# A change to a kernel

A Trainium2 kernel in Tile for eight cores. Each change is traced through the code before it is run; then its result is given, and at the end why.

## The inputs

From the reference program:

~~~python
kernel_name = 'mk_decoder_preln_d1_seqx_r8_921ffb'
~~~

The reference program's inputs, by name, type and shape, before any split over the cores:

~~~text
x: bfloat16 [16, 256, 128]
ctx_1024: bfloat16 [16, 1601, 128]
L0_attn_Wq: bfloat16 [128, 128]
L0_attn_bq: bfloat16 [128]
L0_attn_Wk: bfloat16 [128, 128]
L0_attn_bk: bfloat16 [128]
L0_attn_Wv: bfloat16 [128, 128]
L0_attn_bv: bfloat16 [128]
L0_attn_Wo: bfloat16 [128, 128]
L0_attn_bo: bfloat16 [128]
L0_xattn_prefix_k: bfloat16 [10, 128]
L0_xattn_prefix_v: bfloat16 [10, 128]
L0_ffn_wg: bfloat16 [64, 128]
L0_ffn_shared_w1: bfloat16 [768, 128]
L0_ffn_shared_w2: bfloat16 [128, 384]
L0_ffn_expert_w1: bfloat16 [64, 768, 128]
L0_ffn_expert_w2: bfloat16 [64, 128, 384]
~~~

## The kernel

This version passes the check below.

~~~python
from contextlib import ExitStack
import numpy as np
import ml_dtypes
from concourse import mybir
import concourse.bass as bass
from concourse.kernels.custom_comms.mesh import (
    tile_mesh_allgather_device,
    tile_mesh_alltoall_device,
)
BF = mybir.dt.bfloat16
F16 = mybir.dt.float16
F32 = mybir.dt.float32
I16 = mybir.dt.int16
I32 = mybir.dt.int32
ALU = mybir.AluOpType
ACT = mybir.ActivationFunctionType
AX = mybir.AxisListType
RG = [list(range(8))]
SHARD = ("core_a", "core_b", "hbm")
CAP = 160
def input_shard_spec():
    return {
        "x": (SHARD, None, None),
        "ctx_1024": (SHARD, None, None),
        "L0_ffn_expert_w1": (SHARD, None, None),
        "L0_ffn_expert_w2": (SHARD, None, None),
    }
def _consts():
    P = np.arange(128)
    ident = np.eye(128)
    upper = (P[:, None] <= P[None, :]).astype(np.float32)
    e, t = P // 32, P % 32
    same = e[:, None] == e[None, :]
    strict = (same & (t[:, None] < t[None, :])).astype(np.float32)
    incl = (same & (t[:, None] <= t[None, :])).astype(np.float32)
    causal = np.where(P[None, :] <= P[:, None], 0.0, -1e30)
    ones = np.ones((128, 128))
    tile128 = (t * 128.0 + 256.0)[:, None]
    cb = np.concatenate([ident, causal, ones, upper, strict, incl, tile128, tile128], 1)
    inv = 1.0 / 10000.0 ** (np.arange(0, 128, 2, dtype=np.float32) / 128)
    fr = np.repeat(np.arange(256, dtype=np.float32)[:, None] * inv[None], 2, -1)
    cos, sin = np.cos(fr).T, np.sin(fr).T
    sin = sin * np.where(P % 2 == 0, -1.0, 1.0)[:, None]
    ch = np.concatenate([cos, sin], 1)
    s = np.tile(P[:, None], (1, 5)).astype(np.float32)
    s[:, 4] = 128 + P % 32
    cf = np.concatenate([s, (e * 160.0)[:, None], (e[:, None] == np.arange(4)[None, :]) * 1.0], 1)
    return cb.astype(ml_dtypes.bfloat16), ch.astype(np.float16), cf.astype(np.float32)
def kernel(tc, ins, outs):
    E = mybir.EngineType
    with tc.manual_schedule(engines={E.DVE, E.PE, E.Activation}):
        _kernel(tc, ins, outs)
def _kernel(tc, ins, outs):
    E = mybir.EngineType
    nc = tc.nc
    out = outs[0]
    g = lambda n: ins["L0_" + n]
    x, ctx = ins["x"], ins["ctx_1024"]
    cb_np, ch_np, cf_np = _consts()
    cb_d = nc.inline_tensor(cb_np, name="cb_const")
    ch_d = nc.inline_tensor(ch_np, name="ch_const")
    cf_d = nc.inline_tensor(cf_np, name="cf_const")
    xall = nc.dram_tensor("xall", [4352, 192], F16)
    nc.scalar.preload_act_table_set("natural_log_exp_and_others")
    pid = nc.vector.partition_id()
    es = ExitStack()
    per = es.enter_context(tc.sbuf_pool(name="per", bufs=1))
    pre_cm = tc.sbuf_pool(name="pre", bufs=1)
    pre = pre_cm.__enter__()
    sp, aq, pq = nc.sync.dma_start, nc.scalar.dma_start, nc.gpsimd.dma_start
    V, S, T = nc.vector, nc.scalar, nc.tensor
    eps = per.tile([128, 1], F32, name="eps")
    scr = per.tile([128, 1], F32, name="scr")
    ident16 = per.tile([128, 128], F16, name="ident16")
    xb = per.tile([128, 2, 2, 128], BF, name="xb")
    ch = per.tile([128, 512], F16, name="ch")
    cb = per.tile([128, cb_np.shape[1]], BF, name="cb")
    cf = per.tile([128, cf_np.shape[1]], F32, name="cf")
    wq = per.tile([128, 4, 128], BF, name="wqkvo")
    wsw = per.tile([128, 2, 128], BF, name="wsw")
    bc = per.tile([128, 8], BF, name="bc")
    bcf = per.tile([128, 4], F32, name="bcf")
    bor = per.tile([1, 128], BF, name="bor")
    zrow = per.tile([1, 192], F16, name="zrow")
    va = [pre.tile([128, 13, 129], BF, name=f"va{b}") for b in range(2)]
    kl = [pre.tile([128, 128], BF, name=f"kl{b}") for b in range(2)]
    wgn = pre.tile([64, 128], BF, name="wgn")
    w1n = per.tile([128, 9, 2, 3, 128], BF, name="w1n")
    w2n = per.tile([128, 9, 384], BF, name="w2n")
    V.memset(eps[:], 1e-5)
    for b in range(2):
        V.memset(va[b][:, :, 128:129], 1.0)
    nc.gpsimd.memset(ident16[:], 0.0)
    nc.gpsimd.affine_select(
        out=ident16[:], in_=ident16[:], compare_op=ALU.not_equal, fill=1.0, base=0, pattern=[[-1, 128]], channel_multiplier=1)
    sp(out=xb[:, 0], in_=x[0, :, :].rearrange("(t p) c -> p t c", p=128))
    aq(out=wq[:, 0, :], in_=g("attn_Wq")[:, :])
    aq(out=wq[:, 1, :], in_=g("attn_Wk")[:, :])
    sp(out=xb[:, 1], in_=x[1, :, :].rearrange("(t p) c -> p t c", p=128))
    col = lambda n: g(n)[:].rearrange("(p o) -> p o", o=1)
    for i, n in enumerate(["attn_bq", "attn_bk"]):
        pq(out=bc[:, i : i + 1], in_=col(n))
        src = g(n)[:].rearrange("(p two) -> two p", two=2)
        dst = bc[:, 2 + i : 3 + i].rearrange("(p two) o -> two p o", two=2)
        for j in range(2):
            pq(out=dst[j], in_=src[1 - j].rearrange("(p o) -> p o", o=1))
    sp(out=ch[:], in_=ch_d[:, :])
    aq(out=wq[:, 2, :], in_=g("attn_Wv")[:, :])
    sp(out=cb[:], in_=cb_d[:, :])
    aq(out=wq[:, 3, :], in_=g("attn_Wo")[:, :])
    pq(out=bc[:, 4:5], in_=col("attn_bv"))
    pq(out=bor[:], in_=g("attn_bo")[:].rearrange("(o p) -> o p", o=1))
    for b in range(2):
        sp(out=va[b][0:65, 12, 0:128], in_=ctx[b, 1536:1601, :])
        sp(out=kl[b][0:65, :], in_=ctx[b, 1536:1601, :])
    for b in range(2):
        sp(out=va[b][:, 0:12, 0:128], in_=ctx[b, 0:1536, :].rearrange("(p j) c -> p j c", j=12))
        pq(out=kl[b][65:75, :], in_=g("xattn_prefix_k")[:, :])
        pq(out=va[b][65:75, 12, 0:128], in_=g("xattn_prefix_v")[:, :])
    sp(out=wgn[:], in_=g("ffn_wg")[:, :])
    sp(out=cf[:], in_=cf_d[:, :])
    sp(out=w1n[:, 8], in_=g("ffn_shared_w1")[:, :].rearrange("(a p f) h -> p a f h", a=2, p=128))
    sp(out=w2n[:, 8], in_=g("ffn_shared_w2")[:, :])
    for e in (0, 2, 4, 6, 1, 3, 5, 7):
        sp(out=w1n[:, e], in_=g("ffn_expert_w1")[e, :, :].rearrange("(a p f) h -> p a f h", a=2, p=128))
        if e == 0:
            sp(out=w2n[:, 0:8], in_=g("ffn_expert_w2")[:, :, :].rearrange("e h f -> h e f"))
    cosT, sinT = ch[:, 0:256], ch[:, 256:512]
    ident, causal, ones, upper, strict, incl = (cb[:, i * 128 : i * 128 + 128] for i in range(6))
    tile128 = cb[:, 768:770]
    s_k = lambda k: cf[:, k : k + 1]
    off160 = cf[:, 5:6]
    sel4 = cf[:, 6:10]
    M = per.tile([128, 2, 129], BF, name="M")
    iota_t = per.tile([128, 4096], I16, name="iota_t")
    iota_j = per.tile([128, 640], I16, name="iota_j")
    nc.gpsimd.memset(zrow[:], 0.0)
    pq(out=xall[128:129, :], in_=zrow[:])
    ps1_cm = tc.psum_pool(name="ps1", bufs=1)
    ps = ps1_cm.__enter__()
    NB = dict(S=3, B=2, C=1, T=2)
    def bk(tag, shape, dt=F32, name="bk"):
        return ps.tile(shape, dt, name=name, tag=tag, bufs=NB[tag])
    class Norm:
        def __init__(self, src, dst, name):
            n = len(src)
            self.src, self.dst, self.n = src, dst, n
            self.st = per.tile([128, n, 6], F32, name=name + "st")
            self.mv = per.tile([128, n, 2], F32, name=name + "mv")
            self.rs = per.tile([128, 2, n], F32, name=name + "rs")
        def stats(self, t):
            V.bn_stats(self.st[:, t, :], self.src[t])
            V.bn_aggr(self.mv[:, t, :], self.st[:, t, :])
        def rstd(self):
            S.activation(self.rs[:, 0, :], self.mv[:, :, 1], ACT.Ln, bias=eps[:])
            S.activation(self.rs[:, 1, :], self.rs[:, 0, :], ACT.Exp, scale=-0.5)
        def apply(self, t):
            V.tensor_scalar(
                out=self.dst[t], in0=self.src[t], scalar1=self.mv[:, t, 0:1], scalar2=self.rs[:, 1, t : t + 1],
                op0=ALU.subtract, op1=ALU.mult)
        def front(self):
            for t in range(self.n):
                V.bn_stats(self.st[:, t, :], self.src[t])
            for t in range(self.n):
                V.bn_aggr(self.mv[:, t, :], self.st[:, t, :])
            self.rstd()
        def back(self):
            for t in range(self.n):
                self.apply(t)
    kT = [pre.tile([128, 13 * 128], BF, name=f"kT{b}") for b in range(2)]
    wT = per.tile([128, 81 * 128], BF, name="wT")
    eidx = [8, 0, 2, 4, 6, 1, 3, 5, 7]
    w1T = lambda e, i: wT[:, (eidx.index(e) * 9 + i) * 128 : (eidx.index(e) * 9 + i + 1) * 128]
    w2T = lambda e, f: w1T(e, 6 + f)
    blocks = []
    for b in range(2):
        for j in range(13):
            if j < 12:
                blocks.append((kT[b], j * 128, va[b][:, j, 0:128], 128))
            else:
                blocks.append((kT[b], j * 128, kl[b][0:75, :], 75))
    for n, e in enumerate(eidx):
        for i in range(9):
            src = w1n[:, e, i // 3, i % 3, :] if i < 6 else w2n[:, e, :].rearrange("h (p f) -> h f p", f=3)[:, i - 6, :]
            blocks.append((wT, (n * 9 + i) * 128, src, 128))
    units = []
    for bl in blocks:
        if units and units[-1][0][0] is bl[0] and len(units[-1]) < 8:
            units[-1].append(bl)
        else:
            units.append([bl])
    pend = []
    def flush(eng):
        if pend:
            dst, o, w, tp = pend.pop()
            if eng is S:
                S.copy(dst[:, o : o + w], tp[:, 0:w])
            else:
                V.tensor_copy(dst[:, o : o + w], tp[:, 0:w])
    def fill(engs, alloc=None):
        for c in engs:
            flush(S if c == "S" else V)
            if units:
                u = units.pop(0)
                tp = alloc("XY"[len(units) % 2], [128, 1024], BF, "tp") if alloc else bk("T", [128, 1024], BF, "tp")
                w = 0
                for dst, o, src, kk in u:
                    T.transpose(tp[:, w : w + kk], src, ident[0:kk, 0:kk])
                    w += kk
                pend.append((u[0][0], u[0][1], w, tp))
    B2 = range(2)
    h1 = pre.tile([128, 4, 128], F16, name="h1")
    l1 = [Norm([xb[:, b, t, :] for t in B2], [h1[:, 2 * b + t, :] for t in B2], f"l1{b}") for b in B2]
    for b in B2:
        l1[b].front()
    d, s = (v.rearrange("p i (c two) -> p i c two", two=2) for v in (wsw[:], wq[:, 0:2, :]))
    S.copy(d[:, :, :, 0], s[:, :, :, 1])
    S.copy(d[:, :, :, 1], s[:, :, :, 0])
    for b in B2:
        l1[b].back()
    V.tensor_copy(bcf[:], bc[:, 0:4])
    hT = pre.tile([128, 512], F16, name="hT")
    for b in B2:
        hp = bk("CB"[b], [128, 256], F16, "hp")
        for t in B2:
            T.transpose(hp[:, t * 128 : (t + 1) * 128], h1[:, 2 * b + t, :], ident16[:])
        S.copy(hT[:, b * 256 : b * 256 + 256], hp[:])
    scale = 1.0 / float(np.sqrt(np.float32(128.0)))
    ra = [pre.tile([128, 2, 256], F16, name=f"ra{b}") for b in B2]
    rb = [pre.tile([128, 2, 256], F16, name=f"rb{b}") for b in B2]
    v = pre.tile([128, 4, 128], F16, name="v")
    pqu, pqs = {}, {}
    def rope_pe(b):
        o = slice(b * 256, b * 256 + 256)
        pqu[b], pqs[b] = bk("S", [128, 2, 256], F32, "pqu"), bk("SB"[b], [128, 2, 256], F32, "pqs")
        for dst, w in ((pqs[b], wsw), (pqu[b], wq)):
            for i in B2:
                T.matmul(dst[:, i, :], w[:, i, :], hT[:, o], start=True, stop=True)
        for i in B2:
            S.activation(ra[b][:, i, :], pqu[b][:, i, :], ACT.Identity, bias=bcf[:, i : i + 1])
    def rope_sin(b, i):
        V.scalar_tensor_tensor(
            out=rb[b][:, i, :], in0=pqs[b][:, i, :], scalar=bcf[:, 2 + i : 3 + i], in1=sinT, op0=ALU.add, op1=ALU.mult)
    def rope_cos(b):
        V.tensor_tensor(out=ra[b][:], in0=ra[b][:], in1=cosT.unsqueeze(1).to_broadcast([128, 2, 256]), op=ALU.mult)
    def rope_add(b):
        V.tensor_tensor(out=ra[b][:], in0=ra[b][:], in1=rb[b][:], op=ALU.add)
    def value():
        pv = bk("T", [128, 4, 128], F32, "pv")
        for t in range(4):
            T.matmul(pv[:, t, :], hT[:, t * 128 : (t + 1) * 128], wq[:, 2, :], start=True, stop=True)
        S.copy(v[:], pv[:])
    rope_pe(0)
    rope_pe(1)
    value()
    nc.gpsimd.tensor_copy(M[:, :, 128], tile128)
    nc.gpsimd.iota(iota_j[:, 0:512], pattern=[[160, 4], [1, 128]], base=0, channel_multiplier=0)
    nc.gpsimd.iota(iota_j[:, 512:640], pattern=[[160, 4], [1, 32]], base=128, channel_multiplier=0)
    for c in range(8):
        nc.gpsimd.iota(iota_t[:, c * 512 : c * 512 + 512], pattern=[[1, 512]], base=256 + c * 512, channel_multiplier=0)
    crow = pre.tile([128, 128], F32, name="crow")
    xc = pre.tile([128, 4, 128], F32, name="xc")
    def const_row():
        cps = bk("C", [128, 128], F32, "cps")
        T.matmul(cps[:], bc[:, 4:5].to_broadcast([128, 128]), wq[:, 3, :], start=True, stop=False)
        T.matmul(cps[:], ones[0:1, :], bor[:], start=False, stop=True)
        S.copy(crow[:], cps[:])
        for t in range(4):
            nc.gpsimd.tensor_tensor(out=xc[:, t, :], in0=xb[:, t // 2, t % 2, :], in1=crow[:], op=ALU.add)
    sums = per.tile([128, 2, 4], F32, name="sums")
    nm = per.tile([128, 2, 4], F32, name="nm")
    pr = [pre.tile([128, 384], F16, name=f"pr{b}") for b in B2]
    pT = [pre.tile([128, 384], F16, name=f"pT{b}") for b in B2]
    oT = [pre.tile([128, 256], F16, name=f"oT{b}") for b in B2]
    x1 = [per.tile([128, 2, 128], F32, name=f"x1_{b}") for b in B2]
    sc = {}
    hq = [pre.tile([128, 2, 128], F16, name=f"hq{b}") for b in B2]
    l2 = [Norm([x1[b][:, t, :] for t in B2], [hq[b][:, t, :] for t in B2], f"l2{b}") for b in B2]
    qT = [pre.tile([128, 256], F16, name=f"qT{b}") for b in B2]
    sls = (slice(0, 128), slice(128, 384))
    def scores(b):
        q, k = ra[b][:, 0, :], ra[b][:, 1, :]
        sc[b] = bk("B", [128, 384], F32, f"sc{b}")
        T.matmul(sc[b][:, 0:128], q[:, 0:128], k[:, 0:128], start=True, stop=False)
        T.matmul(sc[b][:, 0:128], ident, causal, start=False, stop=True)
        T.matmul(sc[b][:, 128:384], q[:, 128:256], k[:], start=True, stop=False)
        T.matmul(sc[b][:, 256:384], ident, causal, start=False, stop=True)
    def soft(b):
        for t, sl in enumerate(sls):
            V.tensor_reduce(out=nm[:, 0, 2 * b + t : 2 * b + t + 1], in_=sc[b][:, sl], axis=AX.X, op=ALU.max)
        V.tensor_scalar(
            out=nm[:, 1, 2 * b : 2 * b + 2], in0=nm[:, 0, 2 * b : 2 * b + 2], scalar1=-scale, scalar2=None, op0=ALU.mult)
        for t, sl in enumerate(sls):
            i = 2 * b + t
            S.activation(
                pr[b][:, sl], sc[b][:, sl], ACT.Exp, bias=nm[:, 1, i : i + 1], scale=scale, accum_out=sums[:, 0, i : i + 1])
    def ptrans(b):
        ptp = bk("S", [128, 384], F16, "ptp")
        for j in range(3):
            T.transpose(ptp[:, j * 128 : (j + 1) * 128], pr[b][:, j * 128 : (j + 1) * 128], ident16[:])
        V.tensor_copy(pT[b][:], ptp[:])
    def pvmul(b):
        op = bk("S", [128, 256], F32, "op")
        T.matmul(op[:], v[:, 2 * b, :], pT[b][:, 0:256], start=True, stop=False)
        T.matmul(op[:, 128:256], v[:, 2 * b + 1, :], pT[b][:, 256:384], start=False, stop=True)
        S.copy(oT[b][:], op[:])
        V.reciprocal(sums[:, 1, 2 * b : 2 * b + 2], sums[:, 0, 2 * b : 2 * b + 2])
    def oproj(b):
        pw = bk("S", [128, 2, 128], F32, "pw")
        for t in B2:
            T.matmul(pw[:, t, :], oT[b][:, t * 128 : (t + 1) * 128], wq[:, 3, :], start=True, stop=True)
        for t in B2:
            V.scalar_tensor_tensor(
                out=x1[b][:, t, :], in0=pw[:, t, :], scalar=sums[:, 1, 2 * b + t : 2 * b + t + 1], in1=xc[:, 2 * b + t, :],
                op0=ALU.mult, op1=ALU.add)
        l2[b].front()
    def query(b):
        l2[b].back()
        hp = bk("CB"[b], [128, 256], F16, "hp2")
        for t in B2:
            T.transpose(hp[:, t * 128 : (t + 1) * 128], hq[b][:, t, :], ident16[:])
        S.copy(qT[b][:], hp[:])
    rope_sin(0, 0)
    rope_sin(0, 1)
    rope_cos(0)
    rope_add(0)
    scores(0)
    fill("S")
    rope_sin(1, 0)
    rope_sin(1, 1)
    soft(0)
    rope_cos(1)
    rope_add(1)
    fill("S")
    scores(1)
    const_row()
    ptrans(0)
    soft(1)
    pvmul(0)
    ptrans(1)
    fill("S")
    oproj(0)
    pvmul(1)
    fill("S")
    query(0)
    oproj(1)
    fill("S")
    x2 = [per.tile([128, 2, 128], F32, name=f"x2_{b}") for b in B2]
    x2h = [per.tile([128, 2, 128], F16, name=f"x2h_{b}") for b in B2]
    dg = pre.tile([128, 4, 128], BF, name="dg")
    mx = per.tile([128, 4, 5], F32, name="mx")
    rd = per.tile([128, 4], F32, name="rd")
    xp = [pre.tile([128, 13, 128], F16, name=f"xp{u}") for u in range(4)]
    qu = lambda u: qT[u // 2][:, (u % 2) * 128 : (u % 2 + 1) * 128]
    po = {}
    sqt = {}
    def sq_pe(u, c):
        n = min(512, 1611 - c * 512)
        sqt[u, c] = bk("S", [128, 512], F32, "sq")
        T.matmul(sqt[u, c][:, 0:n], qu(u), kT[u // 2][:, c * 512 : c * 512 + n], start=True, stop=True)
    def sq_max(u, c):
        V.reduce_max(mx[:, u, c : c + 1], sqt[u, c][:, 0 : min(512, 1611 - c * 512)], axis=AX.X)
    def sq_end(u):
        V.tensor_reduce(out=mx[:, u, 4:5], in_=mx[:, u, 0:4], axis=AX.X, op=ALU.max, negate=True)
        V.tensor_scalar(out=dg[:, u, :], in0=ident, scalar1=mx[:, u, 4:5], scalar2=None, op0=ALU.mult)
    def sq(u, c):
        sq_pe(u, c)
        sq_max(u, c)
        if c == 3:
            sq_end(u)
    def sT(u, gi):
        j0 = gi * 4
        n = min(4, 13 - j0)
        kk = 128 if gi < 3 else 75
        s_ = bk("B", [128, 4, 128], F32, "sT")
        for j in range(j0, j0 + n):
            T.matmul(s_[0:kk, j - j0, :], kT[u // 2][:, j * 128 : j * 128 + kk], qu(u), start=True, stop=False)
            T.matmul(s_[0:kk, j - j0, :], ones[:, 0:kk], dg[:, u, :], start=False, stop=True)
        S.activation(xp[u][0:kk, j0 : j0 + n, :], s_[0:kk, 0:n, :], ACT.Exp)
    def pvx(u, gi):
        if gi == 0:
            po[u] = bk("C", [128, 129], F32, "po")
        j0 = gi * 4
        for j in range(j0, min(j0 + 4, 13)):
            kk = 128 if j < 12 else 75
            T.matmul(po[u][:], xp[u][0:kk, j, :], va[u // 2][0:kk, j, :], start=(j == 0), stop=(j == 12))
    def x2u(u):
        b, t = u // 2, u % 2
        V.reciprocal(rd[:, u : u + 1], po[u][:, 128:129])
        V.scalar_tensor_tensor(
            out=x2[b][:, t, :], in0=po[u][:, 0:128], scalar=rd[:, u : u + 1], in1=x1[b][:, t, :], op0=ALU.mult, op1=ALU.add)
    xs = per.tile([128, 4, 192], F16, name="xs")
    hT3 = per.tile([128, 512], F16, name="hT3")
    mk = per.tile([128, 4, 64], BF, name="mk")
    wgT = per.tile([128, 64], BF, name="wgT")
    x2T = per.tile([128, 512], F16, name="x2T")
    m8 = per.tile([128, 4, 8], F32, name="m8")
    nmx = per.tile([128, 4], F32, name="nmx")
    rep = per.tile([128, 4, 64], F32, name="rep")
    ex = per.tile([128, 4, 64], F32, name="ex")
    e8 = per.tile([128, 4, 8], F32, name="e8")
    den = per.tile([128, 2, 4], F32, name="den")
    l3 = [Norm([x2[b][:, t, :] for t in B2], [xs[:, 2 * b + t, 0:128] for t in B2], f"l3{b}") for b in B2]
    lp = {}
    def gate_pe(b):
        hp = bk("S", [128, 256], F16, "hp3")
        for t in B2:
            T.transpose(hp[:, t * 128 : (t + 1) * 128], xs[:, 2 * b + t, 0:128], ident16[:])
        S.copy(hT3[:, b * 256 : b * 256 + 256], hp[:])
    def gate_lp(b):
        lp[b] = bk("S", [128, 2, 64], F32, "lp")
        for t in B2:
            o = b * 256 + t * 128
            T.matmul(lp[b][:, t, :], hT3[:, o : o + 128], wgT[:], start=True, stop=True)
    def top8(b):
        r = slice(2 * b, 2 * b + 2)
        for t in B2:
            V.max(m8[:, 2 * b + t, :], lp[b][:, t, :])
        for t in B2:
            V.match_replace(rep[:, 2 * b + t, :], m8[:, 2 * b + t, :], lp[b][:, t, :], -3.0e38)
        V.tensor_tensor(out=mk[:, r, :], in0=rep[:, r, :], in1=lp[b][:], op=ALU.is_lt)
        V.tensor_scalar(out=nmx[:, r], in0=m8[:, r, 0], scalar1=-1.0, scalar2=None, op0=ALU.mult)
    def gexp(b):
        for t in B2:
            i = 2 * b + t
            S.activation(e8[:, i, :], m8[:, i, :], ACT.Exp, bias=nmx[:, i : i + 1], accum_out=den[:, 0, i : i + 1])
            S.activation(ex[:, i, :], lp[b][:, t, :], ACT.Exp, bias=nmx[:, i : i + 1])
    def gw(b):
        r = slice(2 * b, 2 * b + 2)
        V.tensor_scalar(out=den[:, 0, r], in0=den[:, 0, r], scalar1=1.1920929e-07, scalar2=None, op0=ALU.max)
        V.reciprocal(den[:, 1, r], den[:, 0, r])
        V.tensor_tensor(out=ex[:, r, :], in0=ex[:, r, :], in1=mk[:, r, :], op=ALU.mult)
        V.tensor_tensor(
            out=xs[:, r, 128:192], in0=ex[:, r, :], in1=den[:, 1, r].unsqueeze(2).to_broadcast([128, 2, 64]), op=ALU.mult)
    xv = xall[256:4352, :].rearrange("(r b t p) c -> b r t p c", r=8, b=2, t=2)
    def publish(b):
        tile_mesh_allgather_device(
            tc, xv[b], xs[:, 2 * b : 2 * b + 2, :], "R p t c -> S R t p c", replica_groups=RG, stream=f"h{b}")
    for c in range(4):
        sq_pe(0, c)
        sq_max(0, c)
        if c == 1:
            query(1)
    sq_end(0)
    for c in range(4):
        sq(1, c)
    fill("S")
    for gi in range(4):
        sT(0, gi)
        sq(2, gi)
    fill("S")
    for gi in range(4):
        sT(1, gi)
        if gi < 2:
            pvx(0, 2 * gi)
            pvx(0, 2 * gi + 1)
        if gi == 1:
            x2u(0)
        sq(3, gi)
    fill("S")
    tpg = bk("T", [128, 64], BF, "tpg")
    T.transpose(tpg[:], wgn[:], ident[0:64, 0:64])
    for gi in range(4):
        sT(2, gi)
        if gi < 2:
            pvx(1, 2 * gi)
            pvx(1, 2 * gi + 1)
        if gi == 1:
            x2u(1)
            l3[0].stats(0)
            l3[0].stats(1)
    l3[0].rstd()
    sT(3, 0)
    S.copy(wgT[:], tpg[:])
    l3[0].back()
    sT(3, 1)
    for gi in range(2):
        pvx(2, gi)
    gate_pe(0)
    sT(3, 2)
    for gi in range(2, 4):
        pvx(2, gi)
    sT(3, 3)
    gate_lp(0)
    x2u(2)
    l3[1].stats(0)
    top8(0)
    for gi in range(4):
        pvx(3, gi)
    gexp(0)
    fill("S")
    x2u(3)
    l3[1].stats(1)
    l3[1].rstd()
    gw(0)
    publish(0)
    l3[1].back()
    fill("S")
    gate_pe(1)
    gate_lp(1)
    fill("S")
    top8(1)
    snd = per.tile([128, 2, 128], BF, name="snd")
    cp = bk("S", [128, 2, 128], F32, "cp")
    for gg in B2:
        lm = mk[:].rearrange("p t (e g) -> p (t e) g", g=2)[:, :, gg]
        T.matmul(cp[:, gg, :], lm, upper, start=True, stop=True)
    V.tensor_copy(snd[:], cp[:])
    with tc.collective(replica_groups=RG, shared_outs=[M[:]], sems=1, stream="m") as cc:
        (recv,) = cc.sems
        inc = 0
        for gg in B2:
            inc += cc.remote_dma_broadcast_einops(
                M[:, gg, 0:128], snd[:, gg, :], remote_sem=recv, rearrange="R (t S e) f -> S (e R t) f", sizes=dict(t=4, e=4))
        cc.wait_inc(recv, inc, acquire=[M[:]])
    gexp(1)
    gw(1)
    publish(1)
    nc.scalar.activation(scr[:], eps[:], ACT.Silu)
    for b in B2:
        nc.gpsimd.tensor_copy(x2h[b][:], x2[b][:])
    fill("SS")
    flush(S)
    ps1_cm.__exit__(None, None, None)
    pre_cm.__exit__(None, None, None)
    ps2 = es.enter_context(tc.psum_pool(name="ps2", bufs=1, reuse_waits="tile"))
    moe = es.enter_context(tc.sbuf_pool(name="moe", bufs=1, reuse_waits="tile"))
    NB2 = dict(Q=4, U=2, X=1, Y=1)
    def b2(tag, shape, dt=F32, name="b2"):
        return ps2.tile(shape, dt, name=name, tag=tag, bufs=NB2[tag])
    gs = moe.tile([128, 3, 512], BF, name="gs")
    rng = moe.tile([128, 2, 2], F32, name="rng")
    H = [moe.tile([128, 2, 640], BF, name=f"H{gg}") for gg in B2]
    idf = moe.tile([128, 10], F32, name="idf")
    idi = moe.tile([128, 10], I32, name="idi")
    wsl = moe.tile([128, 10], F32, name="wsl")
    ST = moe.tile([128, 12, 2, 1024], BF, name="ST")
    xg = moe.tile([128, 10, 192], F16, name="xg")
    XT = [moe.tile([128, 4, 160], F16, name=f"XT{gg}") for gg in B2]
    GT = [moe.tile([128, 3, 4, 160], BF, name=f"GT{gg}") for gg in B2]
    Yw = moe.tile([128, 10, 128], BF, name="Yw")
    sup = {}
    def shared_up(f):
        a, c = b2("U", [128, 512], name="sa"), b2("U", [128, 512], name="sc2")
        T.matmul(c[:], w1T(8, 3 + f), hT3[:], start=True, stop=True)
        T.matmul(a[:], w1T(8, f), hT3[:], start=True, stop=True)
        sl = moe.tile([128, 512], BF, name="sl", bufs=2)
        S.activation(sl[:], c[:], ACT.Silu)
        sup[f] = a, sl
    def shared_mul(f):
        V.tensor_tensor(out=gs[:, f, :], in0=sup[f][0][:], in1=sup[f][1][:], op=ALU.mult)
    bp = b2("Y", [128, 2, 2], name="bp")
    T.matmul(bp[:, 0, :], strict, M[:, :, 127], start=True, stop=True)
    T.matmul(bp[:, 1, :], incl, M[:, :, 127], start=True, stop=True)
    V.tensor_scalar(out=rng[:], in0=bp[:], scalar1=float(CAP), scalar2=off160, op0=ALU.min, op1=ALU.add)
    G = {}
    def masks(gg):
        V.tensor_scalar(out=H[gg][:, 0, :], in0=iota_j[:], scalar1=rng[:, 0, gg : gg + 1], scalar2=None, op0=ALU.is_ge)
        V.tensor_scalar(
            out=H[gg][:, 1, :], in0=iota_j[:], scalar1=rng[:, 1, gg : gg + 1], scalar2=-1.0, op0=ALU.is_ge, op1=ALU.mult)
        V.tensor_scalar(
            out=M[:, gg, 0:128], in0=M[:, gg, 0:128], scalar1=bp[:, 0, gg : gg + 1], scalar2=255.0, op0=ALU.add, op1=ALU.min)
    def gmul(n):
        gg, k = done[n]
        G[n] = b2("Q", [128, 129], name="G")
        for h in B2:
            T.matmul(G[n][:], H[gg][:, h, k * 128 : (k + 1) * 128], M[:, gg, :], start=(h == 0), stop=(h == 1))
    def slots(n):
        gg, k = done[n]
        kk = gg * 5 + k
        jk = moe.tile([128, 128], BF, name="jk", bufs=2)
        V.tensor_scalar(
            out=jk[:], in0=G[n][:, 0:128], scalar1=s_k(k), scalar2=G[n][:, 128:129], op0=ALU.is_le, op1=ALU.add,
            accum_out=idf[:, kk : kk + 1])
        V.tensor_copy(idi[:, kk : kk + 1], idf[:, kk : kk + 1])
        nc.gpsimd.indirect_dma_start(
            xg[:, kk, :], None, xall[:, :], bass.IndirectOffsetOnAxis(ap=idi[:, kk : kk + 1], axis=0))
    stv = iota_t[:].rearrange("p (h c i f) -> p h i c f", h=2, c=4, i=2)
    stx = lambda kk, hi: kk if not hi else 10 + kk // 5
    def onehot(kk, i, hi=0, at=None):
        V.tensor_scalar(
            out=ST[:, stx(kk, hi) if at is None else at, i, :].rearrange("p (c f) -> p c f", c=4), in0=stv[:, hi, i],
            scalar1=idf[:, kk : kk + 1], scalar2=None, op0=ALU.is_equal)
    def weight(n):
        gg, k = done[n]
        kk = gg * 5 + k
        if k < 4:
            V.tensor_copy(wsl[:, kk : kk + 1], xg[:, kk, bass.ds(pid * 8 + (128 + 2 * k + gg), 1)])
        else:
            jw = moe.tile([128, 4], F32, name="jw", bufs=2)
            wv = moe.tile([128, 8], F32, name="wv", bufs=2)
            V.tensor_copy(wv[:], xg[:, kk, bass.ds(pid * 8 + 128, 8)])
            V.scalar_tensor_tensor(
                out=jw[:], in0=wv[:].rearrange("p (k g) -> p k g", g=2)[:, :, gg], scalar=1.0, in1=sel4, op0=ALU.mult, op1=ALU.mult,
                accum_out=wsl[:, kk : kk + 1])
    def xpose(n):
        gg, k = done[n]
        kk = gg * 5 + k
        xq = b2("X", [128, 128], F16, "xq")
        T.transpose(xq[:], xg[:, kk, 0:128], ident16[:])
        if k < 4:
            S.copy(XT[gg][:, k, 0:128], xq[:])
        else:
            S.copy(XT[gg][:, :, 128:160], xq[:].rearrange("p (e s) -> p e s", e=4))
    def up(n):
        gg, k = done[n]
        e = k * 2 + gg
        c, a = b2("U", [128, 3, 160], name="ec"), b2("U", [128, 3, 160], name="ea")
        for f in range(3):
            T.matmul(c[:, f, :], w1T(e, 3 + f), XT[gg][:, k, :], start=True, stop=True)
        for f in range(3):
            T.matmul(a[:, f, :], w1T(e, f), XT[gg][:, k, :], start=True, stop=True)
        sl = moe.tile([128, 3, 160], BF, name="sle", bufs=2)
        S.activation(sl[:], c[:], ACT.Silu)
        V.tensor_tensor(out=GT[gg][:, :, k, :], in0=a[:], in1=sl[:], op=ALU.mult)
    def down(n):
        gg, k = done[n]
        kk = gg * 5 + k
        y = b2("Y", [128, 128], name="y")
        if k < 4:
            for f in range(3):
                T.matmul(y[:], GT[gg][:, f, k, 0:128], w2T(k * 2 + gg, f), start=(f == 0), stop=(f == 2))
        else:
            for kq in range(4):
                for f in range(3):
                    T.matmul(
                        y[32 * kq : 32 * kq + 32, :], GT[gg][:, f, kq, 128:160], w2T(kq * 2 + gg, f),
                        start=(f == 0), stop=(f == 2), tile_position=(0, 32 * kq))
        S.activation(Yw[:, kk, :], y[:], ACT.Copy, scale=wsl[:, kk : kk + 1])
    done = [(0, 4), (0, 0), (0, 1), (0, 2), (0, 3), (1, 4), (1, 0), (1, 1), (1, 2), (1, 3)]
    KK = [gg * 5 + k for gg, k in done]
    accs = {}
    def comb(i, hi, n, start, stop, tag="Q", at=None):
        for h in B2:
            qi = (i, hi, h)
            if start:
                accs[qi] = b2(tag[h % len(tag)], [128, 512], name="acc")
            T.matmul(
                accs[qi][:], Yw[:, KK[n], :], ST[:, stx(KK[n], hi) if at is None else at, i, h * 512 : h * 512 + 512],
                start=start, stop=stop)
    so = [moe.tile([128, 8, 256], BF, name=f"so{i}") for i in B2]
    def evac(i, hi, h, eng):
        dst = so[i][:, 4 * hi + 2 * h : 4 * hi + 2 * h + 2, :].rearrange("p c f -> p (c f)")
        if eng is S:
            S.copy(dst, accs[i, hi, h][:])
        else:
            V.tensor_copy(dst, accs[i, hi, h][:])
    masks(0)
    for n in range(4):
        gmul(n)
    slots(0)
    gmul(4)
    slots(1)
    shared_up(0)
    fill("S", b2)
    slots(2)
    masks(1)
    gmul(5)
    gmul(6)
    slots(3)
    gmul(7)
    slots(4)
    shared_mul(0)
    gmul(8)
    slots(5)
    gmul(9)
    fill("S", b2)
    shared_up(1)
    fill("S", b2)
    slots(6)
    shared_mul(1)
    slots(7)
    slots(8)
    shared_up(2)
    while units or pend:
        fill("S", b2)
    slots(9)
    shared_mul(2)
    for b in B2:
        xt = b2("XY"[b], [128, 256], F16, "xt")
        for t in B2:
            T.transpose(xt[:, t * 128 : (t + 1) * 128], x2h[b][:, t, :], ident16[:])
        S.copy(x2T[:, b * 256 : b * 256 + 256], xt[:])
    fl = moe.tile([128, 2, 4], BF, name="fl")
    fi = moe.tile([1, 9], I32, name="fi")
    V.tensor_scalar(
        out=fl[:], in0=idf[:].rearrange("p (g k) -> p g k", k=5)[:, :, 0:4], scalar1=2303.5, scalar2=None, op0=ALU.is_gt)
    def flags():
        fp_ = b2("Y", [1, 8], name="flp")
        T.matmul(fp_[:], ones[:, 0:1], fl[:].rearrange("p g k -> p (g k)"), start=True, stop=True)
        V.tensor_copy(fi[:, 0:8], fp_[:])
        with nc.allow_low_precision("counts up to 1024"):
            V.tensor_reduce(out=fi[:, 8:9], in_=fp_[:], axis=AX.X, op=ALU.add)
        return nc.values_load(
            fi[0:1, 8:9], engines=[E.PE, E.DVE], min_val=0, max_val=1024, skip_runtime_bounds_check_because="a count")
    order = [1, 2, 3, 4, 0, 6, 7, 8, 9, 5]
    ready, low = [], [[], []]
    def step_down(n):
        weight(n)
        down(n)
        ready.append(n)
    def step_comb(i, n):
        comb(i, 0, n, not low[i], len(low[i]) == 9)
        low[i].append(n)
    def hot(n):
        for i in B2:
            onehot(KK[n], i)
    xpose(0)
    xpose(1)
    hot(1)
    up(1)
    xpose(2)
    flag = flags()
    up(2)
    hot(2)
    xpose(3)
    step_down(1)
    for n in (3, 4, 6, 7, 8, 9):
        up(n)
        hot(n)
        if n == 4:
            xpose(5)
        if n < 9:
            xpose(6 if n == 4 else n + 1)
        old = list(ready)
        ready.clear()
        for m in old:
            step_comb(0, m)
            step_comb(1, m)
        if n == 6:
            step_down(4)
            hot(0)
            step_down(0)
        else:
            step_down(n - 1)
    hot(5)
    for i in B2:
        for n in (0, 5):
            onehot(KK[n], i, 1)
    old = list(ready)
    for m in old:
        step_comb(0, m)
    step_down(9)
    step_down(5)
    for m in old:
        step_comb(1, m)
    comb(0, 1, 0, True, False, "U")
    step_comb(0, 9)
    step_comb(0, 5)
    comb(0, 1, 5, False, True, "U")
    def rare(i):
        with tc.If(flag > 0):
            for n in range(1, 10):
                if n != 5:
                    onehot(KK[n], i, 1, KK[n])
                    comb(i, 1, n, False, True, at=KK[n])
    def finish(i):
        rare(i)
        for hi in B2:
            evac(i, hi, 0, S)
            evac(i, hi, 1, V)
        ri = moe.tile([128, 8, 256], BF, name=f"ri{i}")
        tile_mesh_alltoall_device(tc, ri[:], so[i][:], replica_groups=RG, stream=f"a{i}")
        return ri
    def total(i, ri):
        fo = moe.tile([128, 2, 128], BF, name=f"fo{i}")
        fp = [b2("U", [128, 128], name="fp") for t in B2]
        for t in B2:
            tok = bass.ds(i * 256 + t, 128, step=2)
            for f in range(3):
                T.matmul(fp[t][:], gs[:, f, tok], w2T(8, f), start=(f == 0), stop=False)
            T.matmul(fp[t][:], x2T[:, tok], ident16[:], start=False, stop=False)
        for t in B2:
            for r in range(8):
                T.matmul(fp[t][:], ri[:, r, bass.ds(t, 128, step=2)], ident, start=False, stop=(r == 7))
        S.copy(fo[:, 0, :], fp[0][:])
        V.tensor_copy(fo[:, 1, :], fp[1][:])
        og = moe.tile([128, 8, 256], BF, name=f"og{i}")
        tile_mesh_allgather_device(
            tc, og[:], fo[:].rearrange("p t c -> p (t c)"), "R p f -> S p R f", replica_groups=RG, stream=f"o{i}")
        nc.sync.dma_start(out=out[:, :, :].rearrange("(r b) (p t) c -> b p r (t c)", b=2, t=2)[i], in_=og[:])
    ri0 = finish(0)
    step_comb(1, 9)
    step_comb(1, 5)
    for m in (0, 5):
        comb(1, 1, m, m == 0, m == 5, "XY")
    ri1 = finish(1)
    total(0, ri0)
    total(1, ri1)
    es.close()
~~~

## The check

Each version is built for the chip and then run in the instruction-level simulator with its race detector on. The run must end, and the outputs must be finite and agree with the reference within bounds. A version can fail by a data race, a semaphore race, a deadlock, NaN or inf, wrong values, a read of memory that it has not written, or a refusal by the build. The simulator fills memory that was never written with NaN and refuses most reads of bytes that still belong to an earlier tile. Tile gives a tile its slot at its first write; tiles of one tag take their slots in the order in which the code first writes them, while other ready work may be reordered; a deadlock over slots is found when the kernel is built.

## Change 1, to the kernel above

~~~diff
--- before.py
+++ after.py
@@ -519,7 +519,7 @@
     nc.scalar.activation(scr[:], eps[:], ACT.Silu)
     for b in B2:
         nc.gpsimd.tensor_copy(x2h[b][:], x2[b][:])
-    fill("SS")
+    fill("S")
     flush(S)
     ps1_cm.__exit__(None, None, None)
     pre_cm.__exit__(None, None, None)
@@ -539,16 +539,14 @@
     XT = [moe.tile([128, 4, 160], F16, name=f"XT{gg}") for gg in B2]
     GT = [moe.tile([128, 3, 4, 160], BF, name=f"GT{gg}") for gg in B2]
     Yw = moe.tile([128, 10, 128], BF, name="Yw")
-    sup = {}
+    sa = moe.tile([128, 3, 512], BF, name="sa")
+    sl3 = moe.tile([128, 3, 512], BF, name="sl3")
     def shared_up(f):
-        a, c = b2("U", [128, 512], name="sa"), b2("U", [128, 512], name="sc2")
+        a, c = b2("U", [128, 512], name="pa"), b2("U", [128, 512], name="pc")
         T.matmul(c[:], w1T(8, 3 + f), hT3[:], start=True, stop=True)
         T.matmul(a[:], w1T(8, f), hT3[:], start=True, stop=True)
-        sl = moe.tile([128, 512], BF, name="sl", bufs=2)
-        S.activation(sl[:], c[:], ACT.Silu)
-        sup[f] = a, sl
-    def shared_mul(f):
-        V.tensor_tensor(out=gs[:, f, :], in0=sup[f][0][:], in1=sup[f][1][:], op=ALU.mult)
+        S.activation(sl3[:, f, :], c[:], ACT.Silu)
+        S.copy(sa[:, f, :], a[:])
     bp = b2("Y", [128, 2, 2], name="bp")
     T.matmul(bp[:, 0, :], strict, M[:, :, 127], start=True, stop=True)
     T.matmul(bp[:, 1, :], incl, M[:, :, 127], start=True, stop=True)
@@ -577,8 +575,8 @@
             xg[:, kk, :], None, xall[:, :], bass.IndirectOffsetOnAxis(ap=idi[:, kk : kk + 1], axis=0))
     stv = iota_t[:].rearrange("p (h c i f) -> p h i c f", h=2, c=4, i=2)
     stx = lambda kk, hi: kk if not hi else 10 + kk // 5
-    def onehot(kk, i, hi=0, at=None):
-        V.tensor_scalar(
+    def onehot(kk, i, hi=0, at=None, eng=V):
+        eng.tensor_scalar(
             out=ST[:, stx(kk, hi) if at is None else at, i, :].rearrange("p (c f) -> p c f", c=4), in0=stv[:, hi, i],
             scalar1=idf[:, kk : kk + 1], scalar2=None, op0=ALU.is_equal)
     def weight(n):
@@ -612,6 +610,7 @@
             T.matmul(a[:, f, :], w1T(e, f), XT[gg][:, k, :], start=True, stop=True)
         sl = moe.tile([128, 3, 160], BF, name="sle", bufs=2)
         S.activation(sl[:], c[:], ACT.Silu)
+        weight(n)
         V.tensor_tensor(out=GT[gg][:, :, k, :], in0=a[:], in1=sl[:], op=ALU.mult)
     def down(n):
         gg, k = done[n]
@@ -645,13 +644,14 @@
             S.copy(dst, accs[i, hi, h][:])
         else:
             V.tensor_copy(dst, accs[i, hi, h][:])
+    shared_up(0)
     masks(0)
     for n in range(4):
         gmul(n)
     slots(0)
     gmul(4)
     slots(1)
-    shared_up(0)
+    shared_up(1)
     fill("S", b2)
     slots(2)
     masks(1)
@@ -660,22 +660,19 @@
     slots(3)
     gmul(7)
     slots(4)
-    shared_mul(0)
     gmul(8)
     slots(5)
     gmul(9)
-    fill("S", b2)
-    shared_up(1)
+    shared_up(2)
     fill("S", b2)
     slots(6)
-    shared_mul(1)
     slots(7)
     slots(8)
-    shared_up(2)
+    slots(9)
+    for f in range(3):
+        nc.gpsimd.tensor_tensor(out=gs[:, f, :], in0=sa[:, f, :], in1=sl3[:, f, :], op=ALU.mult)
     while units or pend:
         fill("S", b2)
-    slots(9)
-    shared_mul(2)
     for b in B2:
         xt = b2("XY"[b], [128, 256], F16, "xt")
         for t in B2:
@@ -691,12 +688,12 @@
         V.tensor_copy(fi[:, 0:8], fp_[:])
         with nc.allow_low_precision("counts up to 1024"):
             V.tensor_reduce(out=fi[:, 8:9], in_=fp_[:], axis=AX.X, op=ALU.add)
+    def flag_load():
         return nc.values_load(
             fi[0:1, 8:9], engines=[E.PE, E.DVE], min_val=0, max_val=1024, skip_runtime_bounds_check_because="a count")
     order = [1, 2, 3, 4, 0, 6, 7, 8, 9, 5]
     ready, low = [], [[], []]
     def step_down(n):
-        weight(n)
         down(n)
         ready.append(n)
     def step_comb(i, n):
@@ -710,7 +707,9 @@
     hot(1)
     up(1)
     xpose(2)
-    flag = flags()
+    for n in (0, 5):
+        for i in B2:
+            onehot(KK[n], i, 1, eng=nc.gpsimd)
     up(2)
     hot(2)
     xpose(3)
@@ -720,6 +719,7 @@
         hot(n)
         if n == 4:
             xpose(5)
+            flags()
         if n < 9:
             xpose(6 if n == 4 else n + 1)
         old = list(ready)
@@ -729,25 +729,27 @@
             step_comb(1, m)
         if n == 6:
             step_down(4)
+            weight(0)
             hot(0)
             step_down(0)
         else:
             step_down(n - 1)
+    weight(5)
     hot(5)
-    for i in B2:
-        for n in (0, 5):
-            onehot(KK[n], i, 1)
-    old = list(ready)
-    for m in old:
+    for m in ready:
         step_comb(0, m)
+        step_comb(1, m)
+    flag = flag_load()
     step_down(9)
     step_down(5)
-    for m in old:
-        step_comb(1, m)
-    comb(0, 1, 0, True, False, "U")
-    step_comb(0, 9)
-    step_comb(0, 5)
-    comb(0, 1, 5, False, True, "U")
+    for i in B2:
+        comb(i, 1, 0, True, False, ("UU", "XY")[i])
+    for i in B2:
+        step_comb(i, 9)
+        step_comb(i, 5)
+        for h in B2:
+            evac(i, 0, h, (S, V)[h])
+        comb(i, 1, 5, False, True)
     def rare(i):
         with tc.If(flag > 0):
             for n in range(1, 10):
@@ -756,9 +758,8 @@
                     comb(i, 1, n, False, True, at=KK[n])
     def finish(i):
         rare(i)
-        for hi in B2:
-            evac(i, hi, 0, S)
-            evac(i, hi, 1, V)
+        evac(i, 1, 0, S)
+        evac(i, 1, 1, V)
         ri = moe.tile([128, 8, 256], BF, name=f"ri{i}")
         tile_mesh_alltoall_device(tc, ri[:], so[i][:], replica_groups=RG, stream=f"a{i}")
         return ri
@@ -780,10 +781,6 @@
             tc, og[:], fo[:].rearrange("p t c -> p (t c)"), "R p f -> S p R f", replica_groups=RG, stream=f"o{i}")
         nc.sync.dma_start(out=out[:, :, :].rearrange("(r b) (p t) c -> b p r (t c)", b=2, t=2)[i], in_=og[:])
     ri0 = finish(0)
-    step_comb(1, 9)
-    step_comb(1, 5)
-    for m in (0, 5):
-        comb(1, 1, m, m == 0, m == 5, "XY")
     ri1 = finish(1)
     total(0, ri0)
     total(1, ri1)
~~~

### Trace

1. The diff, hunk by hunk.
 - `fill("SS")` becomes `fill("S")`: one unit of weight transposes moves from `ps1` tag T to `ps2` tags X/Y.
 - `sup`, `sl` and `shared_mul` go; `sa` and `sl3` (`[128, 3, 512]` BF) come. `shared_up` empties both U banks on ScalarE.
 - `onehot` gains `eng`; `weight(n)` moves into `up`.
 - `shared_up(0)` to `(2)` are reissued earlier, `slots(9)` moves ahead of the last fills, and three GpSimd multiplies make `gs`.
 - `flags` splits into `flags` and `flag_load`; `flags()` runs at n == 4.
 - The high one-hots for n = 0 and 5 go to GpSimd. `weight(0)` and `weight(5)` become explicit.
 - The tail is reordered: both high accumulations open early on U/U and X/Y, the low halves are evacuated before `rare`, and `finish` evacuates only hi = 1.

2. Do the fills still cover all of `wT`? The blocks are 13 + 13 + 81, so the units are 8, 5, 8, 5, then ten of 8 and one of 1: 15 in all. Before the last call in `ps1` there are 11 `fill("S")` calls; the new one is the twelfth, and `flush(S)` empties `pend`. Twelve units hold 8 × 8 = 64 `wT` blocks, so expert 8 (blocks 0 to 8), read first by `shared_up(0)`, is long written. Three units remain (8, 8, 1). The two explicit fills take two, and `while units or pend` takes the third and flushes it. Nothing is left unwritten before `up(9)`, which is expert 7.

3. Does the changed parity hit `bp` in bank Y? With three left, the first pop leaves 2, so the tag is X; the second leaves 1, Y; the third leaves 0, X. `bp` is last read by `masks(1)`, which DVE issues after `slots(2)`. `slots(2)` needs G[2], which PE issues in `for n in range(4)`, ahead of every fill. The Y fill comes after `gmul(9)`, when PE has already needed `masks(1)`. The third fill reuses X after the second call's `flush(S)` copied the first. No cycle appears here.

4. Can tag U (two banks) block? In `shared_up` c is written first, then a; ScalarE reads c by `S.activation(sl3[:, f, :], c[:], ACT.Silu)` and a by `S.copy(sa[:, f, :], a[:])`. Neither waits on DVE, so `shared_up(1)` and `(2)` need only earlier ScalarE work. PE meets `shared_up(0)` after the `bp` matmuls and before `gmul(0)`, and its inputs `hT3` and `w1T(8, ..)` are complete. The removed DVE multiply held only the a bank; the copy now reads it.

5. Do the Q slots still turn over? G0 to G3 fill four banks. gmul(4) needs slots(0), gmul(5) slots(1), gmul(6) slots(2), gmul(7) slots(3), gmul(8) slots(4), gmul(9) slots(5). Each `slots` is issued on DVE before its `gmul` in the text, and DVE no longer waits for a shared product. After `slots(9)`, the four Q banks go to `accs[i, 0, h]`. That suspicion ends at `slots(9)`, the last reader of G.

6. Is `gs` sound? `nc.gpsimd.tensor_tensor(out=gs[:, f, :], in0=sa..., in1=sl3...)` has only SBUF operands; the Trainium skill's PSUM page bars GpSimd from PSUM alone, and a is first copied to `sa`. All three f slices of both inputs are written by `shared_up(0..2)` before. `total` reads `gs` on PE with a tracked dependency. Rounding a to BF costs about 2^-9 relative, small beside the BF of `gs`.

7. Are the GpSimd one-hots legal and on time? The operands are `stv[:, hi, i]` (I16, SBUF), `idf` (F32 `[128, 1]`) and `ST` (BF). KK[0] = 4 and KK[5] = 9 give rows 10 and 11. `idf` columns 4 and 9 come from slots(0) and slots(5). Values up to 4351 are exact in fp32. DVE writes other rows of `ST`, and `comb(i, 1, 0, ...)` and `comb(i, 1, 5, ...)` wait on the GpSimd writes. Whether the builder takes `is_equal` on that engine is not printed; the Trainium skill does not say.

8. Does each `down` have its weight? `up` runs for 1, 2, 3, 4, 6, 7, 8, 9, each writing column kk of `wsl`. For n = 0, `weight(0)` stands before `step_down(0)` in the n == 6 trip; for n = 5, `weight(5)` precedes `step_down(5)`. In `up`, DVE runs `weight(n)` before the GT product, and `xg` for that n was already transposed for `XT`. The extra wait is on a finished gather.

9. Flags: `fl` is written after `slots(9)`. At n == 4, `flags()` takes bank Y after y of `step_down(2)`, freed by the ScalarE copy into `Yw`, whose `wsl` came from `up(2)`. The `fi` writes precede `flag_load` on both engines, and `flag` is bound before `rare` uses it. Does `for m in ready` mutate? `step_down(9)` is after the loop, so no.

10. The accumulation counts: the trips leave `low[i]` = 1, 2, 3, 4, 0, 6, 7, and `ready` = [8]. The new loop makes 8 entries. `step_comb(i, 9)` sees 8, no stop; `step_comb(i, 5)` sees 9, stop. So the low sums hold ten contributions for each i, before `evac(i, 0, h, ...)`.

11. The high sums: `comb(0, 1, 0, True, False, "UU")` takes both U banks after `up(9)` is read by ScalarE and DVE. `"XY"` takes X after `xpose(9)`'s copy and Y after y of `step_down(5)`, whose ScalarE reader is issued earlier. Each accumulator is 512 fp32, one whole bank, so a `first_mm` clears no other group's bits, as the Trainium skill's PSUM page states the zero region. `comb(i, 1, 5, False, True)` ignores its default tag since `start` is false.

12. Does early evacuation miss anything that `rare` adds? `rare` calls only `comb(i, 1, ...)`, and overwrites `ST[:, KK[n], i]`, whose low readers for the same i are already issued. `so[i]` rows 0 to 3 are written early, 4 to 7 in `finish`; the alltoall follows both. `total` then needs U, freed by `evac(0, 1, ...)` in `finish(0)`; X and Y stay with i = 1 until `finish(1)`. No later tile wants X or Y.

13. Space: `sa` and `sl3` add 6 KiB and two `sl` buffers of 1 KiB leave, so growth is 4 KiB. A rough sum is 70 KiB for `per` and about 106 KiB for `moe`, some 30 KiB below the 208 KiB limit.

14. Weighing: no fault was found. The riskiest new access is PE reading rows 10 and 11 of `ST` written by GpSimd, closed by `onehot(KK[n], i, 1, eng=nc.gpsimd)` for n = 0 and 5 standing well ahead of their first `comb`. The remaining doubt is a refusal of that GpSimd compare by the builder. The forecast is a pass.

Verdict before the run: it passes the check (chance of passing: 83 in 100).

### Result

The version passed the check.

## Why change 1 passed

A near version deadlocked:

~~~text
concourse.bass_interp.DeadlockException: Deadlock detected!
Tile xt_1024 (needed by I-1025, InstMatmult from kernel.py::677) is waiting for a slot of tag 'Y' of pool 'ps2' (bufs=1); all of that tag's slots are held by tp_984.
If the tiles on a line above must be live at the same time, raise bufs= for their tag or give some of them another tag.
Core 0, ins I-1026, InstMatmult from kernel.py::677 deadlocked waiting for instruction I-1025, InstMatmult from kernel.py::677 to start in instruction I-1026
Core 0, ins I-1027, InstTensorCopy from kernel.py::678 deadlocked waiting for instruction I-1026, InstMatmult from kernel.py::677 to complete in instruction I-1027
[cut]
~~~

From that version to this one:

~~~diff
--- before.py
+++ after.py
@@ -672,4 +672,6 @@
     for f in range(3):
         nc.gpsimd.tensor_tensor(out=gs[:, f, :], in0=sa[:, f, :], in1=sl3[:, f, :], op=ALU.mult)
+    while units or pend:
+        fill("S", b2)
     for b in B2:
         xt = b2("XY"[b], [128, 256], F16, "xt")
@@ -677,6 +679,4 @@
             T.transpose(xt[:, t * 128 : (t + 1) * 128], x2h[b][:, t, :], ident16[:])
         S.copy(x2T[:, b * 256 : b * 256 + 256], xt[:])
-    while units or pend:
-        fill("S", b2)
     fl = moe.tile([128, 2, 4], BF, name="fl")
     fi = moe.tile([1, 9], I32, name="fi")
~~~

The version holds because `while units or pend:` runs before `xt = b2("XY"[b], ...)`. Change 1 makes this order matter. Fifteen units exist and twelve are issued under `ps1`, so three remain. Tags come from `"XY"[len(units) % 2]`, giving X, Y, X. The two explicit `fill("S", b2)` calls issue the first two. The second leaves its tile in Y with its copy still in `pend`. The loop then flushes Y, puts the third unit in X and flushes that, so both tags are free for `xt`.

The near version put the loop after the `xt` block. The message names the result: `xt_1024` waits for tag Y of `ps2` (bufs=1), "held by tp_984". The copy that would release `tp_984` is written after the `xt` copies on ScalarE, whose order is kept by `tc.manual_schedule`. The second of those copies waits for the transposes that need Y. The message itself shows the deciding fact, that `xt_1024` waits while the tag's only slot is held by `tp_984`; Tile releases a slot only after every access to its holder.

In the original kernel thirteen units were issued under `ps1`. Three `ps2` fills took the other two and flushed them, so the loop was idle there. The near version's deadlock gives no program, so nothing reaches a chip.

The trace in hindsight. The forecast was right. One remark is false: step 6 calls the rounding of `a` to BF small beside the BF of `gs`, but each is one rounding to the same format, so the two errors are of like size; the outputs stayed within the bounds all the same. Step 2 decided it: twelve units in `ps1`, three left, and the loop "takes the third and flushes it"; recounted, this holds. Step 3 got the tags X, Y, X right and checked `bp` and the reuse of X. It never followed the second unit's tile in Y to `xt`, which also takes X and Y, so the place that broke in the near version stayed untested. Step 14 named the GpSimd one-hots as the riskiest access instead. Step 7 left open whether the builder takes `is_equal` on that engine; the pass shows that build and simulator accept it. Whether a chip does is not run.

To carry over. When a change alters how many deferred copies are still pending, follow each pending tile's tag to the next tile that takes that tag, and, where that tag has no other free slot and `tc.manual_schedule` keeps the order, check that the releasing copy is written before whatever on its engine waits for that next tile.
